# A change to a kernel

A Trainium2 kernel in raw Bass. Each change is traced through the code before it is run; then its result is given, and at the end why.

## The inputs

From the reference program:

~~~python
kernel_name = 'mk_flamingo_gated_d4_seqx_r8_4550b6'
~~~

The reference program's inputs, by name, type and shape:

~~~text
x: float32 [64, 64, 128]
ctx_1024: float32 [64, 64, 128]
fside_Bx16xSxS2_0: float32 [64, 16, 64, 64]
fside_SxS2_0: float32 [64, 64]
mask_Bx1xSxS2_ik1: int32 [64, 1, 64, 64]
mask_BxS2_bf0: bool [64, 64]
g_xattn: float32 [4]
g_ffn: float32 [4]
L0_xattn_Wq: float32 [128, 128]
L0_xattn_bq: float32 [128]
L0_xattn_Wk: float32 [128, 128]
L0_xattn_bk: float32 [128]
L0_xattn_Wv: float32 [128, 128]
L0_xattn_bv: float32 [128]
L0_xattn_Wo: float32 [128, 128]
L0_xattn_bo: float32 [128]
L0_ffn_Wg: float32 [128, 16]
L0_ffn_w1: float32 [16, 128, 512]
L0_ffn_w2: float32 [16, 512, 128]
L1_xattn_Wq: float32 [128, 128]
L1_xattn_bq: float32 [128]
L1_xattn_Wk: float32 [128, 128]
L1_xattn_bk: float32 [128]
L1_xattn_Wv: float32 [128, 128]
L1_xattn_bv: float32 [128]
L1_xattn_Wo: float32 [128, 128]
L1_xattn_bo: float32 [128]
L1_ffn_W_fc: float32 [512, 128]
L1_ffn_ln_w: float32 [512]
L1_ffn_ln_b: float32 [512]
L1_ffn_W_proj: float32 [128, 512]
L2_xattn_W: float32 [128, 128]
L2_xattn_b: float32 [128]
L2_ffn_gate_w: float32 [128, 8]
L2_ffn_gate_b: float32 [8]
L2_ffn_w1: float32 [8, 128, 512]
L2_ffn_b1: float32 [8, 512]
L2_ffn_w2: float32 [8, 512, 128]
L2_ffn_b2: float32 [8, 128]
L2_ffn_ln_g: float32 [128]
L2_ffn_ln_b: float32 [128]
L3_xattn_Wq: float32 [128, 512]
L3_xattn_Wkv: float32 [128, 1024]
L3_xattn_null_kv: float32 [2, 64]
L3_xattn_ln_q_g: float32 [512]
L3_xattn_ln_q_b: float32 [512]
L3_xattn_ln_out_g: float32 [512]
L3_xattn_ln_out_b: float32 [512]
L3_xattn_Wout: float32 [512, 128]
L3_ffn_Wr: float32 [128, 8]
L3_ffn_W1: float32 [8, 128, 512]
L3_ffn_W3: float32 [8, 128, 512]
L3_ffn_W2: float32 [8, 512, 128]
~~~

## The kernel

This version passes the check below. Parts that the changes do not touch are left out, as marked.

~~~python
from contextlib import ExitStack
import concourse.bass as bass
from concourse import mybir
F32 = mybir.dt.float32
BF16 = mybir.dt.bfloat16
I32 = mybir.dt.int32
U32 = mybir.dt.uint32
U8 = mybir.dt.uint8
ALU = mybir.AluOpType
ACT = mybir.ActivationFunctionType
AX = mybir.AxisListType
P = 128
B, S, D = 64, 64, 128
T = B * S
NT = T // P
H16, DH = 16, 8
HALF = H16 // 2
# ... lines 18 to 32 left out
class Core:
    def __init__(self, nc, ctx):
        self.nc, self.ctx = nc, ctx
        sb = self.sb
# ... lines 37 to 39 left out
        self.rstd = sb("rstd", [P, NT])
        self.nmr = sb("nmr", [P, NT])
        self.ctxT = sb("ctxT", [P, T])
# ... lines 43 to 48 stand in the diff
            self.tables[layer, "out"] = nc.dram_tensor(f"{layer}_rows_out", (top * T, D), F32).ap()
    def sb(self, name, shape, dt=F32):
        return self.ctx.enter_context(self.nc.sbuf_tensor(name, shape, dt))
class Phase:
# ... lines 53 to 63 left out
    def sb(self, name, shape, dt=F32):
        return self.ctx.enter_context(self.nc.sbuf_tensor(f"{self.name}_{name}", shape, dt, side=self.side))
    def ps(self, name, shape, dt=F32):
        return self.psum.enter_context(self.nc.psum_tensor(f"{self.name}_{name}", shape, dt, side=self.side))
    def sem(self, name):
        self.sems.append(self.nc.alloc_semaphore(f"{self.name}_{name}"))
        return self.sems[-1]
class Part(Phase):
    def __init__(self, phase, name, side):
        self.nc, self.name, self.sems, self.side = phase.nc, name, phase.sems, side
        self.ctx = phase.ctx.enter_context(ExitStack())
        self.psum = self.ctx.enter_context(ExitStack())
    def release_psum(self):
        self.psum.close()
    def release(self):
        self.ctx.close()
class Programs:
    def __init__(self, sync, tensor, scalar, vector, gpsimd):
        self.sync, self.tensor, self.scalar, self.vector, self.gpsimd = sync, tensor, scalar, vector, gpsimd
def reused(eng, sem, value):
    if not isinstance(value, int) or value > 0:
        eng.wait_ge(sem, value)
def flat(ap):
    return ap.rearrange("b s d -> (b s) d")
def setup(nc, core, x_dram, ctx_dram, g_xattn, g_ffn):
    G = 4
    with Phase(nc, "setup") as ph:
# ... lines 91 to 93 left out
        x_in, g_in, ctx_in = ph.sem("x_in"), ph.sem("g_in"), [ph.sem("ctx_in0"), ph.sem("ctx_in1")]
        filled, ident_done = ph.sem("filled"), ph.sem("ident_done")
        turned_ready, ctxT_done = ph.sem("turned_ready"), ph.sem("ctxT_done")
        summed, gates_done = ph.sem("summed"), ph.sem("gates_done")
# ... lines 98 to 111 left out
        def _(pool):
            pool.memset(core.ident[:, :], 0.0).then_inc(filled, 1)
            pool.memset(core.ones[:, :], 1.0).then_inc(filled, 1)
            pool.wait_ge(filled, 2)
# ... lines 116 to 128 left out
        def _(act):
            act.wait_ge(g_in, 32)
            nc.scalar.activation(core.gates[:, :], g_raw[:, :], ACT.Tanh).then_inc(gates_done, 1)
# ... lines 132 to 140 left out
def statistics(nc, ph, core, name=""):
# ... lines 142 to 146 left out
    stepped, nmr_ready = ph.sem(f"{name}stepped"), ph.sem(f"{name}nmr_ready")
    def on_vector(dve):
        V = nc.vector
        at, done = slice(0, NT), 0
        even, odd = core.bn[:, at, 1], core.bn[:, at, 4]
        V.tensor_tensor(gap[:, at], even, odd, ALU.subtract).then_inc(stepped, 1)
# ... lines 153 to 155 left out
        V.scalar_tensor_tensor(out=gap[:, at], in0=gap[:, at], scalar=0.25, in1=gap[:, at], op0=ALU.mult, op1=ALU.mult).then_inc(stepped, 1)
# ... lines 157 to 171 left out
        V.scalar_tensor_tensor(out=core.nmr[:, at], in0=core.mean[:, at], scalar=-1.0, in1=core.rstd[:, at], op0=ALU.mult, op1=ALU.mult
                               ).then_inc(nmr_ready, 1)
        dve.wait_ge(nmr_ready, 1)
    return on_vector, nmr_ready
def attention16_programs(nc, core, ph, gate, w_dram, b_dram, neg_steps, side=None, fills=(), routing=None, added=None):
# ... lines 177 to 183 left out
    shift = ph.sb("shift", [P, D])
# ... lines 185 to 200 left out
    neg = ph.sb("neg", [P, NT, S])
# ... lines 202 to 206 left out
    ps_o, ps_oT, ps_y = ps_b[:, 0:18 * HALF], ps_b[:, 2 * P:3 * P], ps_b[:, 3 * P:4 * P]
# ... lines 208 to 216 left out
    s = {n: ph.sem(n) for n in names}
# ... lines 218 to 223 left out
    if routing is not None:
        r, wg_dram, cap, route_gate = routing
        router = Router(nc, ph, core, r, wg_dram, cap, cap=cap)
        own_filled = ph.sem("own_filled")
# ... lines 228 to 230 left out
    for table in fills:
# ... lines 232 to 238 left out
    def sync(sp, between=None):
        for k in range(4):
            sp.dma_start(w[:, k, :], w_dram[k]).then_inc(s["w_in"], 16)
        for k in range(3):
            sp.dma_start(bias[:, k:k + 1], b_dram[k].rearrange("(r a) -> r a", a=1)).then_inc(s["b_in"], 16)
        sp.dma_start(bo[:, :], b_dram[3].rearrange("(a r) -> a r", a=1).broadcast_to([P, D])).then_inc(s["b_in"], 16)
        neg_dma(sp)
        if routing is not None:
            router.load(sp)
        if side is not None:
            side_tiles = side.rearrange("(n b) q (g h) k -> n (b q) g (h k)", b=2, g=G)
        for t in range(NT):
            if t == SIDE and between is not None:
                between(sp)
            if side is not None:
                reused(sp, s["masked"], t - SIDE + 1)
                sp.dma_start(side_buf[:, t % SIDE, :, :], side_tiles[t, :, :, :]).then_inc(s[f"side_in{t % SIDE}"], 16)
            if 2 <= t < 2 + len(fill_parts):
                part, width = fill_parts[t - 2]
                sp.wait_ge(s["fill_ready"], 2)
                sp.wait_ge(s["masked"], t - 1)
                if routing is not None and t - 2 < own_parts:
                    sp.dma_start(part, fill_rows[:, :, 0:width]).then_inc(own_filled, 16)
                else:
                    sp.dma_start(part, fill_rows[:, :, 0:width]).then_inc(s["tables_filled"], 16)
        sp.wait_ge(s["tables_filled"], 16 * (len(fill_parts) - (own_parts if routing is not None else 0)))
    def gpsimd(pool):
        pool.memset(which[:, :], 1.0).then_inc(s["filled"], 1)
        pool.memset(vbd[:, :, :, :, :, :], 0.0).then_inc(s["filled"], 1)
# ... lines 268 to 298 left out
            pool.tensor_tensor(core.x[:, t, :], core.x[:, t, :], shift[:, :], ALU.add).then_inc(s["x_shifted"], 1)
# ... lines 300 to 329 left out
            nc.tensor.transpose(ps_x, xn[:, t % 2, :], core.ident[:, :]).then_inc(s["xnT_ps"], 1)
# ... lines 331 to 470 left out
    def vector(dve):
        V = nc.vector
# ... lines 473 to 477 left out
        dve.wait_ge(s["w_in"], 64)
# ... lines 479 to 482 left out
        V.tensor_tensor(shift[:, :], ps_y, bo[:, :], ALU.add).then_inc(s["shift_ready"], 1)
        dve.wait_ge(s["which_ready"], 2)
        V.tensor_reduce(own[:, :], which[:, :].rearrange("p (g h) -> p h g", g=G), AX.X, ALU.add).then_inc(s["own_ready"], 1)
        dve.wait_ge(s["shift_ready"], 1)
        V.tensor_scalar(shift[:, :], shift[:, :], core.gates[:, gate:gate + 1], None, ALU.mult).then_inc(s["shift_gated"], 1)
# ... lines 488 to 498 left out
        def masked(t):
# ... lines 500 to 503 left out
            if side is None:
                V.tensor_tensor(s1[:, :, :].rearrange("p g (h k) -> p g h k", k=S), scored.rearrange("p g (h k) -> p g h k", k=S),
                                neg[:, t, :].unsqueeze(1).unsqueeze(1).broadcast_to([P, G, HG, S]), ALU.add).then_inc(s["masked"], 1)
# ... lines 507 to 524 left out
        def outputs(t):
# ... lines 526 to 532 left out
            V.tensor_tensor(o[:, :].rearrange("p (h d) -> p h d", d=DH), o_ps[:, :, 0:DH],
                            rden[:, :].unsqueeze(2).broadcast_to([P, H16, DH]), ALU.mult).then_inc(s["o_ready"], 1)
        def residual(t):
            if not is_tile(t):
                return
            dve.wait_ge(s["x_shifted"], t + 1)
# ... lines 539 to 572 left out
    def psum_free(pe):
        for name in ("masked", "q_ready", "k_ready", "xnT_ready", "o_ready", "oT_ready", "x_ready"):
            pe.wait_ge(s[name], NT)
        pe.wait_ge(s["v_ready"], 2 * NT)
        pe.wait_ge(s["pT_ready"], 2 * NT)
        if routing is not None:
            for name in ("turned_ready", "lg_read", "pos_read"):
                pe.wait_ge(router.s[name], NT // 4)
    return Programs(sync, tensor, scalar, vector, gpsimd), psum_free, router.scattered if routing is not None else None
class LastCombine:
    GROUP = 4
    NG = NT // GROUP
    def __init__(self, nc, core, ph, r, out, earlier):
        self.nc, self.core, self.r, self.out = nc, core, r, out
# ... lines 587 to 591 left out
        self.x_ready, self.stored = ph.sem("x_ready"), ph.sem("stored")
    def sync(self, sp):
        tiles = self.r.rows_out.rearrange("(k n p) d -> k p n d", k=2, p=P)
        for g in range(self.NG):
            at = slice(g * self.GROUP, (g + 1) * self.GROUP)
            for k in (1, 0):
                sp.dma_start(self.got[:, k, at, :], tiles[k, :, at, :]).then_inc(self.rows_arrived[g], 16)
        x_tiles = flat(self.out).rearrange("(n p) d -> p n d", p=P)
        for g in range(self.NG):
            at = slice(g * self.GROUP, (g + 1) * self.GROUP)
            sp.wait_ge(self.x_ready, (g + 1) * self.GROUP)
            sp.dma_start(x_tiles[:, at, :], self.core.x[:, at, :]).then_inc(self.stored, 16)
        sp.wait_ge(self.stored, 16 * self.NG)
# ... lines 605 to 614 left out
    def vector(self, dve):
        for t in range(NT):
            if t % self.GROUP == 0:
                dve.wait_ge(self.rows_arrived[t // self.GROUP], self.rows_base + 32)
            dve.wait_ge(self.added, self.added_base + t + 1)
            self.nc.vector.scalar_tensor_tensor(out=self.core.x[:, t, :], in0=self.got[:, 0, t, :], scalar=self.r.weight[:, 0, t:t + 1],
                                                in1=self.core.x[:, t, :], op0=ALU.mult, op1=ALU.add).then_inc(self.x_ready, 1)
def build(nc, a, out, stop):
    with ExitStack() as ctx:
        core = Core(nc, ctx)
        setup(nc, core, a["x"], a["ctx_1024"], a["g_xattn"], a["g_ffn"])
        def neg_of_mask(ph, neg, ready):
            raw = ph.sb("mask_raw", [P, NT, S], I32)
            mask_in = ph.sem("mask_in")
# ... lines 629 to 631 left out
            def vector(dve):
                dve.wait_ge(mask_in, 16)
                nc.vector.tensor_scalar(neg[:, :, :], raw[:, :, :], 0.0, MASKED, ALU.is_equal, ALU.mult).then_inc(ready, 1)
                dve.wait_ge(ready, 1)
# ... lines 636 to 639 left out
def neg_of_side(nc, a):
    def steps(ph, neg, ready):
        pad = ph.sb("pad", [P, NT, S], U8)
        side = ph.sb("side_mask", [P, S])
        neg_in = ph.sem("neg_in")
        halved = ph.sem("halved")
# ... lines 646 to 651 left out
        def vector(dve):
            dve.wait_ge(neg_in, 64)
            nc.vector.tensor_scalar(side[:, :], side[:, :], 0.5, None, ALU.mult).then_inc(halved, 1)
            dve.wait_ge(halved, 1)
            nc.vector.scalar_tensor_tensor(out=neg[:, :, :], in0=pad[:, :, :], scalar=MASKED / 2,
                                           in1=side[:, :].unsqueeze(1).broadcast_to([P, NT, S]),
                                           op0=ALU.mult, op1=ALU.add).then_inc(ready, 1)
            dve.wait_ge(ready, 1)
        return dma, vector
    return steps
def attentions_and_experts(nc, core, a, neg_of_mask):
    with Phase(nc, "l0f") as phase:
        r = Routing(phase, core, "l0", 1, 16)
        own = Part(phase, "l0a", "left")
        first, first_psum_free, rows_sent = attention16_programs(
            nc, core, own, 0, [a[f"L0_xattn_W{c}"] for c in "qkvo"], [a[f"L0_xattn_b{c}"] for c in "qkvo"], neg_of_mask,
            fills=[core.tables[k] for k in (("l0", "in"), ("l0", "out"), ("l3", "in"), ("l3", "out"))],
            routing=(r, a["L0_ffn_Wg"], T // 16, 4))
# ... lines 670 to 675 stand in the diff
        second, _, _ = attention16_programs(
            nc, core, Part(phase, "l1a", "left"), 1, [a[f"L1_xattn_W{c}"] for c in "qkvo"], [a[f"L1_xattn_b{c}"] for c in "qkvo"],
            neg_of_side(nc, a), side=a["fside_Bx16xSxS2_0"], added=added)
# ... lines 679 to 684 stand in the diff
                all_stored(sp)
                added.load_rows(sp)
            second.sync(sp, between=load_rows)
        @block.tensor
# ... lines 689 to 696 stand in the diff
            first.scalar(act)
            expert.scalar(act)
            second.scalar(act)
# ... lines 700 to 705 stand in the diff
        def _(pool):
            first.gpsimd(pool)
            expert.gpsimd(pool)
            second.gpsimd(pool)
class Routing:
    def __init__(self, ph, core, layer, top, experts):
        self.top, self.experts = top, experts
        self.rows_in, self.rows_out = core.tables[layer, "in"], core.tables[layer, "out"]
# ... lines 714 to 717 left out
class Router:
    QUAD = 4
    def __init__(self, nc, ph, core, r, wg_dram, stride, bg_dram=None, cap=None, clamp=None):
        self.nc, self.core, self.r = nc, core, r
        self.wg_dram, self.bg_dram, self.stride, self.cap, self.clamp = wg_dram, bg_dram, stride, cap, clamp
        E, top, Q = r.experts, r.top, self.QUAD
        sb = lambda name, shape, dt=F32: ph.sb(f"rt_{name}", shape, dt)
# ... lines 725 to 729 left out
        self.before, self.ones = sb("before", [P, P]), sb("ones", [P, P])
# ... lines 731 to 755 left out
        self.s = {n: ph.sem(f"rt_{n}") for n in names}
# ... lines 757 to 770 left out
    def prepare(self, pool):
        s, E, top = self.s, self.r.experts, self.r.top
        pool.memset(self.ones[:, :], 1.0).then_inc(s["consts"], 1)
# ... lines 774 to 778 left out
        if self.allots:
            pool.iota(self.starts_i[:, :], [[SLOTS, MORE_CHUNKS]], base=0, channel_multiplier=0).then_inc(s["filled"], 1)
# ... lines 781 to 789 left out
        if self.allots:
            pool.wait_ge(s["filled"], 1)
            pool.tensor_copy(self.starts[:, :], self.starts_i[:, :]).then_inc(s["filled"], 1)
# ... lines 793 to 797 left out
    def statistics(self, dve, q, summed):
        if not self.is_quad(q):
            return
        V, core, at = self.nc.vector, self.core, self.tiles(q)
# ... lines 802 to 804 left out
        V.tensor_tensor(gap, even, odd, ALU.subtract).then_inc(self.s["step"], 1)
# ... lines 806 to 808 left out
        V.scalar_tensor_tensor(out=gap, in0=gap, scalar=0.25, in1=gap, op0=ALU.mult, op1=ALU.mult).then_inc(self.s["step"], 1)
# ... lines 810 to 818 left out
        V.scalar_tensor_tensor(out=self.nmr[:, at], in0=mean, scalar=-0.5, in1=self.rstd[:, at], op0=ALU.mult, op1=ALU.mult
                               ).then_inc(self.s["stats_ready"], 1)
# ... lines 821 to 846 left out
        s, core, at = self.s, self.core, self.tiles(q)
# ... lines 848 to 902 left out
    def logits(self, pe, q, ps):
        if not self.is_quad(q):
            return
        E = self.r.experts
# ... lines 907 to 916 left out
        V, E, at, s = self.nc.vector, self.r.experts, self.tiles(q), self.s
# ... lines 918 to 933 left out
        V, E, at, s = self.nc.vector, self.r.experts, self.tiles(q), self.s
# ... lines 935 to 985 left out
    def spots(self, dve, q, ps):
        if not self.is_quad(q) or self.cap is None:
            return
        V, E, Q, s = self.nc.vector, self.r.experts, self.QUAD, self.s
        dve.wait_ge(s["pos_ps"], q + 1)
        pos = ps[:, 0:Q * E].rearrange("p (t e) -> p t e", e=E)
        self._step(dve, V.tensor_tensor(self.over[:, :, :], pos, self.over_tokens(self.full[:, :]), ALU.is_ge))
        V.scalar_tensor_tensor(out=self.spot[:, :, :], in0=self.over[:, :, :], scalar=NOWHERE, in1=pos, op0=ALU.mult, op1=ALU.add
                               ).then_inc(s["pos_read"], 1)
# ... lines 995 to 997 left out
        V, E, Q, at, s, top = self.nc.vector, self.r.experts, self.QUAD, self.tiles(q), self.s, self.r.top
# ... lines 999 to 1032 left out
        V, E, NC, s, r = self.nc.vector, self.r.experts, MORE_CHUNKS, self.s, self.r
# ... lines 1034 to 1072 left out
        V = self.nc.vector
# ... lines 1074 to 1080 left out
        V, w = self.nc.vector, self.r.weight
# ... lines 1082 to 1088 left out
def expert_programs(nc, core, ph, r, sets, inner, w1_dram, w2_dram, act_func, w3_dram=None, b1_dram=None, b2_dram=None, dynamic=False, earlier=None, rows_by_scalar=None):
    F = w1_dram.shape[2]
    FC = F // P
    A = CHUNK // P
# ... lines 1093 to 1108 left out
    ps_y = [ph.ps(f"ps_y{k}", [P, 512]) for k in range(A)]
# ... lines 1110 to 1145 left out
    def sync(sp, rows_ready=None, behind_first=None):
        def load_set(u, k):
            if not isinstance(u, int) or u > 0:
                passed(sp, "y_ready", u * STEP + (k + 1 - BUFS) * inner)
            e = u * BUFS + k
            if dynamic:
                at = r.chunk_expert[0:1, e:e + 1] if isinstance(e, int) else r.chunk_expert[0:1, bass.ts(e, 1)]
                e = sp.value_load(at, min_val=0, max_val=r.experts - 1)
            sp.dma_start(w1[:, k, :], w1_dram[e, :, :]).then_inc(sems[f"w_in{k}"], 16)
            if w3 is not None:
                sp.dma_start(w3[:, k, :], w3_dram[e, :, :]).then_inc(sems[f"w_in{k}"], 16)
            if b1 is not None:
                sp.dma_start(b1[:, k, :], b1_dram[e, :, :]).then_inc(sems[f"w_in{k}"], 16)
            if b2 is not None:
                sp.dma_start(b2[:, k, :], b2_dram[e, :, :].broadcast_to([P, D])).then_inc(sems[f"w_in{k}"], 16)
            sp.dma_start(w2[:, k, :, :], w2_tiles[e, :, :, :]).then_inc(sems[f"w_in{k}"], 16)
        def one(u, c):
            ahead = rows_ready is not None and isinstance(u, int) and u == 0
            if ahead and c == 0:
                for k in range(BUFS):
                    load_set(u, k)
                if rows_by_scalar is None:
                    rows_ready(sp)
            if not ahead and c % inner == 0:
                load_set(u, c // inner)
            if rows_by_scalar is None:
                load_rows(sp, u, c)
            if ahead and c == STEP - 1 and behind_first is not None:
                behind_first(sp)
        run(sp, one)
# ... lines 1176 to 1190 left out
                                     ).then_inc(sems["h_ps"], 1)
# ... lines 1192 to 1195 left out
                                     ).then_inc(sems["h_ps"], 1)
# ... lines 1197 to 1231 left out
    def vector(dve):
        def copy_x(u, c):
            q = u * STEP + c
            passed(dve, "xT_ps", q + 1)
            freed(dve, "h_ps", (q - 1) * FC)
            nc.vector.tensor_copy(xT[:, c % 2, :], ps_x[:, :]).then_inc(sems["xT_ready"], 1)
        def one(u, c):
            q, k, b = u * STEP + c, c // inner, c % 2
            if w3 is not None:
                for f in range(FC):
                    passed(dve, "s_ready", q * FC + (f + 1))
                    if f == 0:
                        freed(dve, "y_ps", q - 1)
                    nc.vector.tensor_tensor(hT[:, b, f, :], sT[:, f % 2, :], ps_h[2 + f % 2][:, 0:CHUNK], ALU.mult
                                            ).then_inc(sems["h_ready"], 1)
            if not is_last(u, c):
                copy_x(*((u, c + 1) if c + 1 < STEP else (u + 1, 0)))
            if b2 is not None:
                set_arrived(dve, u, c)
            passed(dve, "y_ps", q + 1)
            freed(dve, f"stored{b}", u * (8 * A * STEP) + 16 * A * (c // 2))
            nc.vector.tensor_copy(target[:, b, :], rows[:, c % ROWS, :, D]).then_inc(sems["target_ready"], 1)
            for a in range(A):
                if b2 is not None:
                    last = nc.vector.tensor_tensor(y[:, b, a, :], ps_y[a][:, 0:D], b2[:, k, :], ALU.add)
                else:
                    last = nc.vector.tensor_copy(y[:, b, a, :], ps_y[a][:, 0:D])
            last.then_inc(sems["y_ready"], 1)
        copy_x(0, 0)
        run(dve, one)
# ... lines 1262 to 1276 left out
    def psum_free(pe):
        passed(pe, "xT_ready", sets * inner)
        passed(pe, "h_ready", sets * inner * FC)
        passed(pe, "y_ready", sets * inner)
# ... lines 1281 to 1291 left out
def slotted_programs(nc, core, ph, held, r, stride, w1_dram, w2_dram, act_func, w3_dram=None, b1_dram=None, b2_dram=None, earlier=None):
    F = w1_dram.shape[2]
    FC = F // P
    E = r.experts
# ... lines 1296 to 1311 left out
    ps_y = [ph.ps(f"ps_y{k}", [P, 512]) for k in range(2)]
# ... lines 1313 to 1334 left out
            sp.dma_start(w2[:, e * F:e * F + F], w2_dram[e, :, :]).then_inc(sems["w_in"], 16)
        if b1 is not None:
            sp.dma_start(b1[:, :].rearrange("p (e f) -> p e f", e=E), b1_dram.rearrange("e p f -> p e f")).then_inc(sems["w_in"], 16)
        if b2 is not None:
            sp.dma_start(b2[:, :], b2_dram.rearrange("e a d -> a (e d)").broadcast_to([P, E * D])).then_inc(sems["w_in"], 16)
    def sync(sp, rows_ready, allotted):
        def load_first(q, e):
            k = q % ROWS
            freed(sp, "h_ps", (q - ROWS + 1) * FC)
            sp.dma_start(w1[:, k, :], w1_dram[e, :, :]).then_inc(sems[f"in{k}"], 16)
            if w3 is not None:
                sp.dma_start(w3[:, k, :], w3_dram[e, :, :]).then_inc(sems[f"in{k}"], 16)
        for q in range(ROWS):
            load_first(q, q)
        rows_ready(sp)
        for q in range(N):
            if q == E:
                sp.wait_ge(allotted, 1)
            if q < E:
                first, e = q * stride, q
                tile = r.rows_in[first:first + SLOTS, :]
            else:
                first = sp.value_load(r.chunk_base[0:1, q - E:q - E + 1], min_val=0, max_val=E * stride - SLOTS)
                e = first // stride
                tile = r.rows_in[bass.ds(first, SLOTS), :]
            if q >= ROWS:
                load_first(q, e)
            freed(sp, "y_ready", 2 * (q - ROWS + 1))
            sp.dma_start(rows[:, q % ROWS, :], tile).then_inc(sems[f"in{q % ROWS}"], 16)
# ... lines 1364 to 1379 left out
            last.then_inc(sems["h_ps"], 1)
# ... lines 1381 to 1391 left out
        before = None
# ... lines 1393 to 1415 left out
    def vector(dve, allotted, between=None):
        chosen = {}
        def gated(q, f):
# ... lines 1419 to 1436 left out
        def stored(q):
# ... lines 1438 to 1442 left out
            if b2 is not None:
                nc.vector.tensor_tensor(y[:, q % RING, :], ps_y[q % 2][:, 0:D], b2[:, columns(chosen.pop(q), D, 0, D)], ALU.add).then_inc(sems["y_ready"], 1)
            else:
                nc.vector.tensor_copy(y[:, q % RING, :], ps_y[q % 2][:, 0:D]).then_inc(sems["y_ready"], 1)
# ... lines 1447 to 1468 left out
    def psum_free(pe):
        passed(pe, "xT_ready", per_x * N)
        passed(pe, "h_ready", N * FC)
        passed(pe, "y_ready", 2 * N)
# ... lines 1473 to 1475 left out
    return Programs(sync, tensor, scalar, vector, gpsimd), load_weights, all_stored, psum_free, (sems, end)
class FirstCombine:
    GROUP = 8
    NG = NT // GROUP
    def __init__(self, nc, core, ph, r):
        self.nc, self.core, self.r = nc, core, r
        self.got = ph.sb("got", [P, NT, D])
        self.arrived = [ph.sem(f"rows_arrived{g}") for g in range(self.NG)]
        self.m, self.half = ph.sb("moments", [P, NT, 2]), ph.sb("half", [P, self.GROUP])
        self.veps, self.minus = ph.sb("veps", [P, NT]), ph.sb("minus", [P, NT])
        self.s = {n: ph.sem(n) for n in ("added", "summed", "aggregated", "filled", "root_steps", "nmr_ready")}
# ... lines 1487 to 1506 left out
    def ready(self, pool):
        pool.memset(self.half[:, :], -0.5).then_inc(self.s["filled"], 1)
        pool.wait_ge(self.s["filled"], 1)
# ... lines 1510 to 1520 left out
class Combine:
    def __init__(self, nc, core, ph, r, norm, gate):
        self.nc, self.core, self.r, self.norm, self.gate = nc, core, r, norm, gate
# ... lines 1524 to 1531 left out
        self.s = {n: ph.sem(n) for n in (
            "lnp_in filled gated shifted scaled summed bn_ready mom_ready root_steps normed gained added "
            "xbn_ready x_mom_ready eps_ready").split()}
        self.arrived = [ph.sem(f"arrived{q}") for q in range(self.NQ)]
# ... lines 1536 to 1550 left out
    def prepare(self, pool):
        pool.memset(self.half[:, :], -0.5).then_inc(self.s["filled"], 1)
        pool.memset(self.eps_squared[:, :], LN_EPS * LN_EPS).then_inc(self.s["filled"], 1)
        pool.memset(self.eps_once[:, :], LN_EPS).then_inc(self.s["filled"], 1)
    def gain(self, dve):
        V, s = self.nc.vector, self.s
        dve.wait_ge(s["lnp_in"], 32)
        for k in range(2):
            V.tensor_scalar(self.lnp[:, k, :], self.lnp[:, k, :], self.core.gates[:, self.gate:self.gate + 1], None, ALU.mult).then_inc(s["gated"], 1)
    def shift(self, dve, q):
# ... lines 1561 to 1563 left out
        dve.wait_ge(self.s["gated"], 2)
# ... lines 1565 to 1590 left out
    def root(self, pool, q):
# ... lines 1592 to 1595 left out
        pool.wait_ge(s["filled"], 3)
# ... lines 1597 to 1608 left out
    def update(self, pool, q):
# ... lines 1610 to 1612 left out
        pool.wait_ge(s["gated"], 2)
# ... lines 1614 to 1616 left out
        pool.tensor_tensor(got, got, self.lnp[:, 0, :].unsqueeze(1).broadcast_to([P, 4, D]), ALU.mult).then_inc(s["gained"], 1)
# ... lines 1618 to 1629 left out
    def x_eps_of(self, act, t):
        if not self.is_tile(t):
            return
        act.wait_ge(self.s["filled"], 3)
# ... lines 1634 to 1656 stand in the diff
        xnT = ph.sb("xnT", [P, 2, P])
        h = ph.sb("h", [P, 2, F])
        hT = ph.sb("hT", [P, 2, F])
        bn = ph.sb("bn", [P, 2, 6])
        mv = ph.sb("mv", [P, 2, 2])
        ve = ph.sb("ve", [P, 2, 1])
        rs = ph.sb("rs", [P, 2, 1])
        ps_x = [ph.ps(f"ps_x{k}", [P, P]) for k in range(2)]
# ... lines 1665 to 1671 stand in the diff
        def for_tile(part):
            def run(t, k):
                if not isinstance(t, int) or 0 <= t < NT:
                    part(t, k)
# ... lines 1676 to 1685 stand in the diff
                n = min(step, table.shape[0] - first)
                sp.dma_start(table[first:first + n, :].rearrange("(p a) d -> p a d", p=P), empty[:, 0:n // P, :]).then_inc(s["table_filled"], 16)
                count += 1
# ... lines 1689 to 1699 stand in the diff
                reused(pool, s["x_ready"], t - 1)
# ... lines 1701 to 1707 stand in the diff
                root(t + 2, t % 2)
# ... lines 1709 to 1727 stand in the diff
                reused(pe, s["xnT_ready"], t - 1)
                nc.tensor.transpose(ps_x[k][:, :], xn[:, k, :], core.ident[:, :]).then_inc(s["xnT_ps"], 1)
            @for_tile
            def hidden(t, k):
                pe.wait_ge(s["xnT_ready"], t + 1)
                reused(pe, s["h_ready"], t - 1)
                nc.tensor.matmul(ps_h[k][:, :], xnT[:, k, :], q_fc[:, :], start=True, stop=True).then_inc(s["h_ps"], 1)
# ... lines 1735 to 1742 left out
            def project(t, k):
                pe.wait_ge(s["hT_ready"], t + 1)
                reused(pe, s["x_ready"], t - 1)
                for f in range(FC):
                    last = nc.tensor.matmul(ps_y[k][:, :], hT[:, k, f * P:(f + 1) * P], w_out[:, f, :], start=(f == 0), stop=(f == FC - 1))
# ... lines 1748 to 1755 left out
        def _(act):
            @for_tile
            def turned_x(t, k):
                act.wait_ge(s["xnT_ps"], t + 1)
                reused(act, s["h_ps"], t - 1)
                nc.scalar.copy(xnT[:, k, :], ps_x[k][:, :]).then_inc(s["xnT_ready"], 1)
            @for_tile
            def hidden(t, k):
                act.wait_ge(s["h_ps"], t + 1)
# ... lines 1765 to 1776 left out
                turned_h(t, k)
                hidden(t + 2, k)
        @block.vector
# ... lines 1780 to 1812 stand in the diff
                V.tensor_scalar(xn[:, k, :], core.x[:, t, :], core.mean[:, bass.ts(t, 1)], core.rstd[:, bass.ts(t, 1)],
                                ALU.subtract, ALU.mult).then_inc(s["xn_ready"], 1)
            @for_tile
# ... lines 1816 to 1822 stand in the diff
                reused(dve, s["rs_ready"], t - 1)
                V.tensor_scalar(ve[:, k, :], mv[:, k, 1:2], LN_EPS, None, ALU.add).then_inc(s["ve_ready"], 1)
            @for_tile
            def residual(t, k):
                dve.wait_ge(s["y_ps"], t + 1)
                dve.wait_ge(s["rs_ready"], t + 1)
                dve.wait_ge(s["x_shifted"], t + 1)
# ... lines 1830 to 1836 stand in the diff
                residual(t - 1, (t - 1) % 2)
                variance(t + 2, t % 2)
def pair_programs(nc, core, ph, gate, wT_dram, b_dram, ctx_dram, pad_dram, r, gate_w, gate_b, temp):
# ... lines 1840 to 1845 left out
    neg = ph.sb("neg", [P, NT, P])
# ... lines 1847 to 1862 left out
    s = {n: ph.sem(n) for n in ("w_in pad_in across_ready neg_ready c_ps yp_ready first_ready xn_ready xnT_ps xnT_ready p_ps "
                                "xp_ready s_ps sum_max p_ready pT_ps pT_ready o_ps den_gate x_ready summed").split()}
    cx_in = [ph.sem(f"cx_in{k}") for k in range(CX)]
# ... lines 1866 to 1868 left out
    def sync(sp):
        sp.dma_start(wT[:, :], wT_dram).then_inc(s["w_in"], 16)
        sp.dma_start(b[:, :], b_dram.rearrange("(r a) -> r a", a=1)).then_inc(s["w_in"], 16)
        src = pad_dram.rearrange("(a b) k -> a (b k)", a=1)
        sp.dma_start(pad[:, :, :, :].rearrange("p b n k -> p (b n k)"), src.broadcast_to([P, NT * P])).then_inc(s["pad_in"], 16)
        ctx_tiles = flat(ctx_dram).rearrange("(n p) d -> p n d", p=P)
        for k in range(CX):
            part = slice(k * NT // CX, (k + 1) * NT // CX)
            sp.dma_start(cx[:, part, :], ctx_tiles[:, part, :]).then_inc(cx_in[k], 16)
        router.load(sp)
    def gpsimd(pool):
# ... lines 1880 to 1885 left out
        for t in range(G, NT):
            pool.tensor_scalar(xn[:, t, :], core.x[:, t, :], core.mean[:, t:t + 1], core.rstd[:, t:t + 1],
                               ALU.subtract, ALU.mult).then_inc(s["xn_ready"], 1)
# ... lines 1889 to 1892 left out
    def tensor(pe):
        pe.wait_ge(s["w_in"], 32)
# ... lines 1895 to 1899 left out
        def turn_x(c):
# ... lines 1901 to 1904 left out
            else:
                pe.wait_ge(s["xn_ready"], c * G)
# ... lines 1907 to 1909 left out
            last.then_inc(s["xnT_ps"], 1)
        def project(c):
            if not is_step(c):
                return
            pe.wait_ge(s["xnT_ready"], c + 1)
# ... lines 1915 to 1955 left out
    def scalar(act):
        nc.scalar.preload_act_table(ACT.Exp)
        act.wait_ge(s["w_in"], 32)
        def turned_x(c):
            if not is_step(c):
                return
            act.wait_ge(s["xnT_ps"], c + 1)
            reused(act, s["p_ps"], c)
            nc.scalar.copy(xnT[:, :], ps_x[:, :]).then_inc(s["xnT_ready"], 1)
# ... lines 1965 to 2000 left out
    def vector(dve):
        V = nc.vector
# ... lines 2003 to 2014 left out
        def softmax(c):
# ... lines 2016 to 2022 left out
            V.tensor_reduce(nmx[:, :], s1[:, :, :], AX.X, ALU.max, negate=True).then_inc(s["sum_max"], 1)
        def residual(c):
# ... lines 2025 to 2029 left out
            V.tensor_scalar(rgate[:, :], rg[:, :], core.gates[:, gate:gate + 1], None, ALU.mult).then_inc(s["den_gate"], 1)
# ... lines 2031 to 2055 left out
    def psum_free(pe):
        pe.wait_ge(s["yp_ready"], NSTEP)
        pe.wait_ge(s["xnT_ready"], NSTEP)
        pe.wait_ge(s["xp_ready"], NSTEP)
        pe.wait_ge(s["sum_max"], 2 * NSTEP)
        pe.wait_ge(s["pT_ready"], NSTEP)
        pe.wait_ge(s["x_ready"], NT)
        pe.wait_ge(router.s["turned_ready"], NT // 4)
        pe.wait_ge(router.s["allotted"], 1)
# ... lines 2065 to 2068 left out
def linear_programs(nc, core, ph, before, gate, wq_dram, wkv_dram, null_kv, lnq_g, lnq_b, lno_g, lno_b, wout_dram, r, wr_dram, stride, cap, route_gate):
    HD = 64
    H = 8
    I = H * HD
    J = I // P
# ... lines 2074 to 2088 left out
    w_out = ph.sb("w_out", [P, J, D])
# ... lines 2090 to 2092 left out
    ones = ph.sb("ones", [P, P])
    shift = ph.sb("shift", [P, D])
# ... lines 2095 to 2127 left out
    ps_x, ps_y, ps_m = ps_q[:, 0:P], ps_ym[:, 0:D], ps_ym[:, D:2 * D]
# ... lines 2129 to 2211 left out
            pool.tensor_tensor(core.x[:, t, :], core.x[:, t, :], shift[:, :], ALU.add).then_inc(s["x_shifted"], 1)
# ... lines 2213 to 2257 left out
            nc.tensor.transpose(ps_x, core.x[:, t, :], core.ident[:, :]).then_inc(s["xnT_ps"], 1)
# ... lines 2259 to 2470 left out
    def vector(dve):
        V = nc.vector
# ... lines 2473 to 2488 left out
        V.scalar_tensor_tensor(out=wqg[:, :], in0=ps_q[:, :], scalar=-1.0 / D, in1=wqc[:, :], op0=ALU.mult, op1=ALU.add).then_inc(s["weights_made"], 1)
# ... lines 2490 to 2494 left out
        V.scalar_tensor_tensor(out=w_out[:, :, :], in0=ps_kv[:, 0:D].unsqueeze(1).broadcast_to([P, J, D]), scalar=-1.0 / I, in1=w_log[:, :, :],
                               op0=ALU.mult, op1=ALU.add).then_inc(s["weights_made"], 1)
# ... lines 2497 to 2499 left out
        def key_maximum(t):
# ... lines 2501 to 2504 left out
            V.tensor_reduce(nmk0[:, t % 2, :], ps_kv[:, :].rearrange("p (c k) -> p c k", k=S), AX.X, ALU.max, negate=True).then_inc(s["mk_ready"], 1)
# ... lines 2506 to 2546 left out
        def query_maximum(t):
# ... lines 2548 to 2551 left out
            V.tensor_reduce(nmq[:, :], qb[:, t % 2, :, :], AX.X, ALU.max, negate=True).then_inc(s["mq_ready"], 1)
# ... lines 2553 to 2557 left out
        def outputs(t):
# ... lines 2559 to 2562 left out
            V.tensor_tensor(o1[:, t % 2, :].rearrange("p (j h d) -> p h j d", h=2, d=HD), o_view[:, :, :, 0:HD],
                            rq[:, :, :].unsqueeze(3).broadcast_to([P, 2, J, HD]), ALU.mult).then_inc(s["o1_ready"], 1)
# ... lines 2565 to 2574 left out
        def residual(t):
# ... lines 2576 to 2579 left out
            dve.wait_ge(s["x_shifted"], t + 1)
# ... lines 2581 to 2620 left out
    def psum_free(pe):
        for name in ("xnT_ready", "qsq_ready", "qb_ready", "kc_ready", "v_ready", "cmb_ready", "kS_ready", "qT_ready", "oT_ready", "o1_ready", "x_ready"):
            pe.wait_ge(s[name], NT)
        pe.wait_ge(router.s["turned_ready"], NT // 4)
        pe.wait_ge(router.s["lg_read"], NT // 4)
        pe.wait_ge(router.s["pos_read"], NT // 4)
        pe.wait_ge(router.s["allotted"], 1)
    return Programs(None, tensor, scalar, vector, gpsimd), weights, prepare, psum_free, router.scattered, router.s["allotted"]
def pairs_to_end(nc, core, a, r2, r3, out):
    with Phase(nc, "l23") as phase:
        small = Part(phase, "l2c", "left")
        combine = Combine(nc, core, small, r2, (a["L2_ffn_ln_g"], a["L2_ffn_ln_b"]), 6)
        before = Part(phase, "l2a", "left")
# ... lines 2634 to 2637 left out
        expert, expert_weights, all_stored, psum_free, used = slotted_programs(
# ... lines 2639 to 2658 left out
        last = LastCombine(nc, core, Part(phase, "l3c", "left"), r3, out, combine)
# ... lines 2660 to 2676 left out
        def _(pe):
# ... lines 2678 to 2680 left out
            psum_free(pe)
# ... lines 2682 to 2692 left out
        def _(dve):
            pairs.vector(dve)
            combine.gain(dve)
            def shift(q):
                combine.shift(dve, q - 16)
            expert.vector(dve, allotted, between=shift)
# ... lines 2699 to 2702 left out
        def _(pool):
# ... lines 2704 to 2706 left out
            prepare(pool)
            expert.gpsimd(pool)
            attention.gpsimd(pool)
# ... lines 2710 to 2716 stand in the diff
        r = Routing(ph, core, "l2", 2, 8)
        with Phase(nc, "l3f") as ph3:
            r3 = Routing(ph3, core, "l3", 2, 8)
            pairs_to_end(nc, core, a, r, r3, out)
LAYOUT = {
    "fside_Bx16xSxS2_0": lambda a: a.transpose(0, 2, 1, 3),
    "mask_BxS2_bf0": lambda a: a.reshape(-1, 2, a.shape[1]).transpose(1, 0, 2).reshape(2, -1),
# ... lines 2724 to 2727 left out
    "L1_ffn_W_fc": lambda a: a.T,
    "L1_ffn_W_proj": lambda a: a.T,
    "L1_ffn_ln_w": lambda a: a.reshape(-1, P).T,
    "L1_ffn_ln_b": lambda a: a.reshape(-1, P).T,
# ... lines 2732 to 2734 left out
    "L2_ffn_b1": lambda a: a.reshape(a.shape[0], -1, P).transpose(0, 2, 1),
    "L2_ffn_b2": lambda a: a.reshape(a.shape[0], 1, -1),
    "L2_ffn_w2": lambda a: a.reshape(a.shape[0], -1, P, a.shape[2]).transpose(0, 2, 1, 3).reshape(a.shape[0], P, -1),
    "L3_ffn_W2": lambda a: a.reshape(a.shape[0], -1, P, a.shape[2]).transpose(0, 2, 1, 3).reshape(a.shape[0], P, -1),
}
STOP = 99
def kernel(**inputs):
# ... lines 2742 to 2747 left out
    for name, a in inputs.items():
# ... lines 2749 to 2753 left out
        aps[name] = nc.dram_tensor(f"in_{name}", a.shape, _mybir.dt.from_np(a.dtype), kind="ExternalInput").ap()
# ... lines 2755 to 2758 left out
~~~

## The check

Each version is built for the chip and then run in the instruction-level simulator with its race detector on. The run must end, and the outputs must be finite and agree with the reference within bounds. A version can fail by a data race, a semaphore race, a deadlock, NaN or inf, wrong values, a read of memory that it has not written, or a refusal by the build. The simulator fills memory that was never written with NaN and refuses most reads of bytes that still belong to an earlier tile.

## Change 1, to the kernel above

~~~diff
--- before.py
+++ after.py
@@ -43,6 +43,7 @@
         self.ident = sb("ident", [P, P])
         self.ones = sb("ones", [1, P])
         self.gates = sb("gates", [P, 8])
+        self.q_fc, self.w_out, self.w_shift = sb("q_fc", [P, 4 * P]), sb("w_out", [P, 4, D]), sb("w_shift", [P, D])
         self.tables = {}
         for layer, slots, top in (("l0", T, 1), ("l2", 8 * L2_STRIDE + CHUNK, 2), ("l3", MAX_SLOTS + FILL * P, 2)):
             self.tables[layer, "in"] = nc.dram_tensor(f"{layer}_rows_in", (slots, ROW), F32).ap()
@@ -670,6 +671,9 @@
         own.release_psum()
         part = Part(phase, "l0e", "right")
         expert, all_stored, psum_free, _ = expert_programs(nc, core, part, r, 16, 1, a["L0_ffn_w1"], a["L0_ffn_w2"], ACT.Relu)
+        ternary_part = Part(phase, "l1w", "right")
+        ternary, ternary_psum_free = ternary_weights(nc, core, ternary_part, 5, a["L1_ffn_W_fc"], a["L1_ffn_W_proj"], a["L1_ffn_ln_w"], a["L1_ffn_ln_b"])
+        ternary_part.release_psum()
         part.release_psum()
         own.release()
         added = FirstCombine(nc, core, Part(phase, "l0c", "right"), r)
@@ -679,6 +683,7 @@
         block = phase.ctx.enter_context(nc.Block())
         @block.sync
         def _(sp):
+            ternary.sync(sp)
             first.sync(sp)
             expert.sync(sp, rows_ready=rows_sent)
             def load_rows(sp):
@@ -689,8 +694,10 @@
         def _(pe):
             first.tensor(pe)
             first_psum_free(pe)
+            ternary.tensor(pe)
             expert.tensor(pe)
             psum_free(pe)
+            ternary_psum_free(pe)
             second.tensor(pe)
         @block.scalar
         def _(act):
@@ -700,6 +707,7 @@
         @block.vector
         def _(dve):
             first.vector(dve)
+            ternary.vector(dve)
             expert.vector(dve)
             second.vector(dve)
         @block.gpsimd
@@ -1634,23 +1642,78 @@
         act.wait_ge(self.s["x_mom_ready"], t + 1)
         self.nc.scalar.activation(self.eps[:, t:t + 1], self.x_moments[:, t, 1:2], ACT.Identity, scale=LN_EPS, bias=self.eps_squared[:, :]
                                   ).then_inc(self.s["eps_ready"], 1)
-def ternary_ffn(nc, core, name, gate, wfcT_dram, wprojT_dram, ln_w, ln_b, table):
+def ternary_weights(nc, core, ph, gate, wfcT_dram, wprojT_dram, ln_w, ln_b):
     F = wfcT_dram.shape[1]
     FC = F // P
+    wfc = ph.sb("wfc", [P, F])
+    wproj = ph.sb("wproj", [P, FC, D])
+    pos = ph.sb("pos", [P, F])
+    neg = ph.sb("neg", [P, F])
+    q_proj = ph.sb("q_proj", [P, FC, D])
+    lnw = ph.sb("lnw", [P, FC])
+    lnb = ph.sb("lnb", [P, FC])
+    sums = ph.sb("sums", [P, 2])
+    thr = ph.sb("thr", [P, 4])
+    ones = ph.sb("ones", [P, P])
+    ps_w = ph.ps("ps_w", [P, 512])
+    q_fc, w_out, shift = core.q_fc, core.w_out, core.w_shift
+    s = {n: ph.sem(n) for n in "w_in filled summed0 sums_ps signs quantised shift_ps shift_ready gated col_ps folded".split()}
+    def sync(sp):
+        sp.dma_start(wfc[:, :], wfcT_dram).then_inc(s["w_in"], 16)
+        sp.dma_start(wproj[:, :, :], wprojT_dram.rearrange("(f p) d -> p f d", p=P)).then_inc(s["w_in"], 16)
+        sp.dma_start(lnw[:, :], ln_w).then_inc(s["w_in"], 16)
+        sp.dma_start(lnb[:, :], ln_b).then_inc(s["w_in"], 16)
+    def tensor(pe):
+        pe.wait_ge(s["filled"], 1)
+        pe.wait_ge(s["summed0"], 2)
+        nc.tensor.matmul(ps_w[:, 0:2], ones[:, :], sums[:, :], start=True, stop=True).then_inc(s["sums_ps"], 1)
+        pe.wait_ge(s["quantised"], 3)
+        for f in range(FC):
+            last = nc.tensor.matmul(ps_w[:, P:P + D], lnb[:, f:f + 1].broadcast_to([P, P]), q_proj[:, f, :], start=(f == 0), stop=(f == FC - 1))
+        last.then_inc(s["shift_ps"], 1)
+        pe.wait_ge(s["gated"], 1)
+        for f in range(FC):
+            last = nc.tensor.matmul(ps_w[:, 2 * P:2 * P + D], ones[:, :], w_out[:, f, :], start=(f == 0), stop=(f == FC - 1))
+        last.then_inc(s["col_ps"], 1)
+    def vector(dve):
+        V = nc.vector
+        V.memset(ones[:, :], 1.0).then_inc(s["filled"], 1)
+        dve.wait_ge(s["w_in"], 64)
+        for k, w in enumerate((wfc[:, :], wproj[:, :, :].rearrange("p f d -> p (f d)"))):
+            V.tensor_reduce(sums[:, k:k + 1], w, AX.X, ALU.add, apply_absolute_value=True).then_inc(s["summed0"], 1)
+        dve.wait_ge(s["sums_ps"], 1)
+        V.tensor_scalar(thr[:, 0:2], ps_w[:, 0:2], 1.0 / (P * F), 1e-6, ALU.mult, ALU.add).then_inc(s["signs"], 1)
+        dve.wait_ge(s["signs"], 1)
+        V.tensor_scalar(thr[:, 2:4], thr[:, 0:2], -0.5, None, ALU.mult).then_inc(s["signs"], 1)
+        dve.wait_ge(s["signs"], 2)
+        V.tensor_scalar(thr[:, 0:2], thr[:, 0:2], 0.5, None, ALU.mult).then_inc(s["signs"], 1)
+        dve.wait_ge(s["signs"], 3)
+        for k, (w, q) in enumerate(((wfc[:, :], q_fc[:, :]), (wproj[:, :, :].rearrange("p f d -> p (f d)"), q_proj[:, :, :].rearrange("p f d -> p (f d)")))):
+            n = 3 + 2 * k
+            reused(dve, s["quantised"], k)
+            V.tensor_scalar(pos[:, :], w, thr[:, k:k + 1], None, ALU.is_gt).then_inc(s["signs"], 1)
+            V.tensor_scalar(neg[:, :], w, thr[:, 2 + k:3 + k], None, ALU.is_lt).then_inc(s["signs"], 1)
+            dve.wait_ge(s["signs"], n + 2)
+            V.tensor_tensor(q, pos[:, :], neg[:, :], ALU.subtract).then_inc(s["quantised"], 1)
+        dve.wait_ge(s["quantised"], 2)
+        V.tensor_tensor(w_out[:, :, :], q_proj[:, :, :], lnw[:, :].unsqueeze(2).broadcast_to([P, FC, D]), ALU.mult).then_inc(s["quantised"], 1)
+        dve.wait_ge(s["quantised"], 3)
+        V.tensor_scalar(w_out[:, :, :], w_out[:, :, :], core.gates[:, gate:gate + 1], None, ALU.mult).then_inc(s["gated"], 1)
+        dve.wait_ge(s["shift_ps"], 1)
+        V.tensor_scalar(shift[:, :], ps_w[:, P:P + D], core.gates[:, gate:gate + 1], None, ALU.mult).then_inc(s["shift_ready"], 1)
+        dve.wait_ge(s["col_ps"], 1)
+        dve.wait_ge(s["gated"], 1)
+        V.scalar_tensor_tensor(out=w_out[:, :, :], in0=ps_w[:, 2 * P:2 * P + D].unsqueeze(1).broadcast_to([P, FC, D]), scalar=-1.0 / F, in1=w_out[:, :, :],
+                               op0=ALU.mult, op1=ALU.add).then_inc(s["folded"], 1)
+    def psum_free(pe):
+        pe.wait_ge(s["folded"], 1)
+        pe.wait_ge(s["shift_ready"], 1)
+    return Programs(sync, tensor, None, vector, None), psum_free
+def ternary_ffn(nc, core, name, table):
+    F = core.q_fc.shape[1]
+    FC = F // P
     with Phase(nc, name) as ph:
-        wfc = ph.sb("wfc", [P, F])
-        wproj = ph.sb("wproj", [P, FC, D])
-        pos = ph.sb("pos", [P, F])
-        neg = ph.sb("neg", [P, F])
-        q_fc = ph.sb("q_fc", [P, F])
-        q_proj = ph.sb("q_proj", [P, FC, D])
-        w_out = ph.sb("w_out", [P, FC, D])
-        lnw = ph.sb("lnw", [P, FC])
-        lnb = ph.sb("lnb", [P, FC])
-        shift = ph.sb("shift", [P, D])
-        sums = ph.sb("sums", [P, 2])
-        thr = ph.sb("thr", [P, 4])
-        ones = ph.sb("ones", [P, P])
+        q_fc, w_out, shift = core.q_fc, core.w_out, core.w_shift
         half = ph.sb("half", [P, 1])
         empty = ph.sb("empty", [P, FILL, ROW])
         xn = ph.sb("xn", [P, 2, D])
@@ -1665,7 +1728,7 @@
         ps_h = [ph.ps(f"ps_h{k}", [P, F]) for k in range(2)]
         ps_t = [ph.ps(f"ps_t{k}", [P, F]) for k in range(2)]
         ps_y = [ph.ps(f"ps_y{k}", [P, D]) for k in range(2)]
-        s = {n: ph.sem(n) for n in ("w_in filled summed0 sums_ps signs quantised shift_ps shift_ready gated col_ps folded x_shifted xn_ready xnT_ps xnT_ready h_ps "
+        s = {n: ph.sem(n) for n in ("filled x_shifted xn_ready xnT_ps xnT_ready h_ps "
                                     "h_ready bn_ready mv_ready ve_ready rs_ready hT_ps hT_ready y_ps x_ready summed empty_ready table_filled").split()}
         root_on_vector, nmr_ready = statistics(nc, ph, core)
         block = ph.ctx.enter_context(nc.Block())
@@ -1676,10 +1739,6 @@
             return run
         @block.sync
         def _(sp):
-            sp.dma_start(wfc[:, :], wfcT_dram).then_inc(s["w_in"], 16)
-            sp.dma_start(wproj[:, :, :], wprojT_dram.rearrange("(f p) d -> p f d", p=P)).then_inc(s["w_in"], 16)
-            sp.dma_start(lnw[:, :], ln_w).then_inc(s["w_in"], 16)
-            sp.dma_start(lnb[:, :], ln_b).then_inc(s["w_in"], 16)
             sp.wait_ge(s["empty_ready"], 2)
             count, step = 0, P * FILL
             for first in range(0, table.shape[0], step):
@@ -1689,11 +1748,10 @@
             sp.wait_ge(s["table_filled"], 16 * count)
         @block.gpsimd
         def _(pool):
-            pool.memset(ones[:, :], 1.0).then_inc(s["filled"], 1)
             pool.memset(half[:, :], -0.5).then_inc(s["filled"], 1)
             pool.memset(empty[:, :, 0:D], 0.0).then_inc(s["empty_ready"], 1)
             pool.memset(empty[:, :, D:ROW], NOWHERE).then_inc(s["empty_ready"], 1)
-            pool.wait_ge(s["filled"], 2)
+            pool.wait_ge(s["filled"], 1)
             @for_tile
             def root(t, k):
                 pool.wait_ge(s["ve_ready"], t + 1)
@@ -1701,7 +1759,6 @@
                 pool.tensor_tensor(rs[:, k, :], ve[:, k, :], half[:, :], ALU.pow).then_inc(s["rs_ready"], 1)
             @for_tile
             def shifted(t, k):
-                pool.wait_ge(s["shift_ready"], 1)
                 pool.wait_ge(s["xn_ready"], t + 1)
                 pool.tensor_tensor(core.x[:, t, :], core.x[:, t, :], shift[:, :], ALU.add).then_inc(s["x_shifted"], 1)
             for t in range(-3, NT + 1):
@@ -1709,19 +1766,6 @@
                 shifted(t + 2, t % 2)
         @block.tensor
         def _(pe):
-            pe.wait_ge(s["filled"], 2)
-            pe.wait_ge(s["summed0"], 2)
-            nc.tensor.matmul(ps_y[0][:, 0:2], ones[:, :], sums[:, :], start=True, stop=True).then_inc(s["sums_ps"], 1)
-            pe.wait_ge(s["quantised"], 3)
-            for f in range(FC):
-                last = nc.tensor.matmul(ps_y[0][:, 0:D], lnb[:, f:f + 1].broadcast_to([P, P]), q_proj[:, f, :], start=(f == 0), stop=(f == FC - 1))
-            last.then_inc(s["shift_ps"], 1)
-            pe.wait_ge(s["gated"], 1)
-            for f in range(FC):
-                last = nc.tensor.matmul(ps_y[1][:, 0:D], ones[:, :], w_out[:, f, :], start=(f == 0), stop=(f == FC - 1))
-            last.then_inc(s["col_ps"], 1)
-            pe.wait_ge(s["shift_ready"], 1)
-            pe.wait_ge(s["folded"], 1)
             @for_tile
             def turn_x(t, k):
                 pe.wait_ge(s["xn_ready"], t + 1)
@@ -1780,33 +1824,6 @@
         def _(dve):
             V = nc.vector
             root_on_vector(dve)
-            dve.wait_ge(s["w_in"], 64)
-            for k, w in enumerate((wfc[:, :], wproj[:, :, :].rearrange("p f d -> p (f d)"))):
-                V.tensor_reduce(sums[:, k:k + 1], w, AX.X, ALU.add, apply_absolute_value=True).then_inc(s["summed0"], 1)
-            dve.wait_ge(s["sums_ps"], 1)
-            V.tensor_scalar(thr[:, 0:2], ps_y[0][:, 0:2], 1.0 / (P * F), 1e-6, ALU.mult, ALU.add).then_inc(s["signs"], 1)
-            dve.wait_ge(s["signs"], 1)
-            V.tensor_scalar(thr[:, 2:4], thr[:, 0:2], -0.5, None, ALU.mult).then_inc(s["signs"], 1)
-            dve.wait_ge(s["signs"], 2)
-            V.tensor_scalar(thr[:, 0:2], thr[:, 0:2], 0.5, None, ALU.mult).then_inc(s["signs"], 1)
-            dve.wait_ge(s["signs"], 3)
-            for k, (w, q) in enumerate(((wfc[:, :], q_fc[:, :]), (wproj[:, :, :].rearrange("p f d -> p (f d)"), q_proj[:, :, :].rearrange("p f d -> p (f d)")))):
-                n = 3 + 2 * k
-                reused(dve, s["quantised"], k)
-                V.tensor_scalar(pos[:, :], w, thr[:, k:k + 1], None, ALU.is_gt).then_inc(s["signs"], 1)
-                V.tensor_scalar(neg[:, :], w, thr[:, 2 + k:3 + k], None, ALU.is_lt).then_inc(s["signs"], 1)
-                dve.wait_ge(s["signs"], n + 2)
-                V.tensor_tensor(q, pos[:, :], neg[:, :], ALU.subtract).then_inc(s["quantised"], 1)
-            dve.wait_ge(s["quantised"], 2)
-            V.tensor_tensor(w_out[:, :, :], q_proj[:, :, :], lnw[:, :].unsqueeze(2).broadcast_to([P, FC, D]), ALU.mult).then_inc(s["quantised"], 1)
-            dve.wait_ge(s["quantised"], 3)
-            V.tensor_scalar(w_out[:, :, :], w_out[:, :, :], core.gates[:, gate:gate + 1], None, ALU.mult).then_inc(s["gated"], 1)
-            dve.wait_ge(s["shift_ps"], 1)
-            V.tensor_scalar(shift[:, :], ps_y[0][:, 0:D], core.gates[:, gate:gate + 1], None, ALU.mult).then_inc(s["shift_ready"], 1)
-            dve.wait_ge(s["col_ps"], 1)
-            dve.wait_ge(s["gated"], 1)
-            V.scalar_tensor_tensor(out=w_out[:, :, :], in0=ps_y[1][:, 0:D].unsqueeze(1).broadcast_to([P, FC, D]), scalar=-1.0 / F, in1=w_out[:, :, :],
-                                   op0=ALU.mult, op1=ALU.add).then_inc(s["folded"], 1)
             @for_tile
             def normalise(t, k):
                 reused(dve, s["xnT_ps"], t - 1)
@@ -1816,7 +1833,6 @@
             def variance(t, k):
                 dve.wait_ge(s["h_ready"], t + 1)
                 V.bn_stats(bn[:, k, :], h[:, k, :]).then_inc(s["bn_ready"], 1)
-                dve.wait_ge(s["w_in"], 64)
                 dve.wait_ge(s["bn_ready"], t + 1)
                 V.bn_aggr(mv[:, k, :], bn[:, k, :]).then_inc(s["mv_ready"], 1)
                 dve.wait_ge(s["mv_ready"], t + 1)
@@ -1830,7 +1846,6 @@
                 V.scalar_tensor_tensor(out=core.x[:, t, :], in0=ps_y[k][:, :], scalar=rs[:, k, :],
                                        in1=core.x[:, t, :], op0=ALU.mult, op1=ALU.add).then_inc(s["x_ready"], 1)
                 dve.wait_ge(s["x_ready"], t + 1)
-                dve.wait_ge(s["w_in"], 64)
                 V.bn_stats(core.bn[:, t, :], core.x[:, t, :]).then_inc(s["summed"], 1)
             for t in range(-3, NT + 1):
                 normalise(t + 3, (t + 1) % 2)
@@ -2710,7 +2725,7 @@
             third.gpsimd(pool)
             last.gpsimd(pool)
 def build_rest(nc, core, a, out, stop):
-    ternary_ffn(nc, core, "l1f", 5, a["L1_ffn_W_fc"], a["L1_ffn_W_proj"], a["L1_ffn_ln_w"], a["L1_ffn_ln_b"], core.tables["l2", "in"])
+    ternary_ffn(nc, core, "l1f", core.tables["l2", "in"])
     if stop <= 4:
         return
     with Phase(nc, "l2f") as ph:
~~~

### Trace

1. Hunks in order.
 - Core gains `q_fc` [P,512], `w_out` [P,4,D], `w_shift` [P,D].
 - Phase l0f gains a Part "l1w" on the right, built by `ternary_weights`. Its PSUM is released just before the expert's.
 - sync: `ternary.sync` goes first.
 - tensor: `ternary.tensor` sits after `first_psum_free`, and `ternary_psum_free` before `second.tensor`.
 - vector: `ternary.vector` sits between first and expert.
 - `ternary_weights` holds the old weight preparation. Its scratch is now one PSUM tile `ps_w` [P,512], with slices 0:2, P:P+D and 2P:2P+D in place of `ps_y[0]` and `ps_y[1]`. The `ones` memset moves from gpsimd to vector, and `filled` is counted to 1.
 - `ternary_ffn` loses the buffers, loads, matmuls and vector steps, and several waits: `w_in`, `filled` on PE, `shift_ready`, `folded`. The pool wait on `filled` drops from 2 to 1.
 - The call in `build_rest` loses its weight arguments.

2. Space. Core grows by 2048+2048+512 = 4608 bytes per partition. l1w holds five 2 KiB tiles (`wfc`, `wproj`, `pos`, `neg`, `q_proj`), 512 bytes of `ones` and a few tiny tiles, about 10.5 KiB. The other tiles of phase l0f are mostly left out, so the sum cannot be formed. In PSUM, `ps_w` is 2 KiB, exactly one bank. The expert's tiles other than `ps_y` are not shown, so the bank total is also open. The printed lines give no refusal.

3. Stack order of the Parts. The right side pushes l0e then l1w. The releases run `ternary_part.release_psum()` then `part.release_psum()`, last in first out. l1w's SBUF is not released, so "l0c" lands beyond it. `own` is on the left and still live when l1w is allocated, so the early loads into `wfc` cannot hit first's tiles. The names carry the Part's prefix (`l1w_ones`, `l1w_neg`), so they do not clash with core's `ones`.

4. PSUM handover. Can `ps_w` lie over banks of first? PE passes `first_psum_free(pe)` before `ternary.tensor(pe)`, which waits for the readers' final counts. Can second's tiles lie over `ps_w`? `ternary_psum_free` waits `folded` 1 and `shift_ready` 1, the last vector reads of columns 2P:3P and P:2P. The thr read is earlier on the same chain. Both handovers hold.

5. Deadlock. SP only issues the four loads and goes on. DVE reaches `ternary.vector` after first.vector, adds 2 to `summed0`, and waits `sums_ps`. PE needs first's counts, which first.vector and first.scalar supply without any ternary semaphore. PE then does the sums and waits `quantised` 3. DVE supplies 1 and 2 from the loop and 3 from the multiplication by `lnw`, all before it waits on `shift_ps`. DVE raises `gated` before waiting `shift_ps`; PE raises `shift_ps` before waiting `gated`. No cycle.

6. SBUF order in `ternary_weights`. `w_in` 64 is four loads of 16, the full count. PE reads `lnb` without its own `w_in` wait, but `quantised` 3 follows DVE's `dve.wait_ge(s["w_in"], 64)`. thr: `signs` 1, 2, 3 are each waited for. Loop k=0: `signs` reaches 5, n+2 = 5. k=1: `reused(dve, s["quantised"], 1)` precedes the rewriting of `pos`, then `signs` 7 = n+2. `w_out` is scaled in place after `quantised` 3 while PE's shift matmuls read `lnb` and `q_proj`, different bytes. The fold rewrites `w_out` after `col_ps`. These are ordered.

7. PSUM order inside the one bank. First the sums: PE writes columns 0:2, DVE reads them after `sums_ps`, and PE's next write waits on `quantised` 3, which follows `signs` 1. That pair is ordered.

8. Next the shift group and the column-sum group. PE:
 - `last.then_inc(s["shift_ps"], 1)`, after writing columns 128:256;
 - `pe.wait_ge(s["gated"], 1)`;
 - four matmuls into `ps_w[:, 2 * P:2 * P + D]`, columns 256:384.
 
 DVE:
 - the scaling of `w_out` raises `gated`;
 - `dve.wait_ge(s["shift_ps"], 1)`;
 - `V.tensor_scalar(shift[:, :], ps_w[:, P:P + D], ...)`.
 
 Does anything order the DVE read of 128:256 against PE's writes to 256:384? `gated` is raised by the instruction before the read, not by the read. PE does not wait on `shift_ready` until `psum_free`, after the expert. DVE waits on `col_ps` only after issuing the read. The two are unordered.

9. Do they meet in one bank? `ps_w` is 512 fp32 columns, 2048 bytes, which is one bank if aligned, as a 2 KiB bank-sized tile. Columns 128:256 are bytes 512 to 1023 and columns 256:384 are bytes 1024 to 1535, on the same 128 partitions. The Trainium skill's PSUM page says that a TensorE write and a VectorE read on one bank and quadrant at once raise PSUM_COLLISION even at disjoint columns, and that nothing arbitrates. In the removed code the shift was in `ps_y[0]` and the column sums in `ps_y[1]`, separate tiles; the merge into one tile is new.

10. Is the overlap likely? Both start at about the same moment. If `gated` is already up when the shift group ends, PE goes straight to the column matmuls as DVE starts its read. The scaling is one pass over 512 elements, while PE has four fp32 matmuls to run from the same `quantised` 3, so `gated` plausibly comes first. If instead it comes late, DVE's read is issued right after it and meets the same matmuls.

11. A further hazard at that place: `start=True` of the column group clears written-bits over the whole bank, but not data, and the shift group is already finished. No value is lost by that clear.

12. `ternary_ffn` after removal. `q_fc`, `w_out` and `shift` now come from core, written in phase l0f. How a phase closes is left out, but core.x passes between phases the same way. PE's `filled` wait covered the removed `ones`. `shift_ready` and `folded` guarded the core buffers now made earlier. Pool's `filled` 1 matches the single `half` memset; `empty_ready` remains 2. The `w_in` waits in `variance` and `residual` guarded no bytes read there. The shapes match while F = 4P, as core's `4 * P` fixes.

13. Weighing. SBUF ordering, semaphore counts and handovers close. One fault stands: DVE's read of `ps_w[:, P:P + D]` and PE's matmuls into `ps_w[:, 2 * P:2 * P + D]` share a bank with no semaphore between. The bytes are disjoint, so a detector that compares only bytes would stay silent; a check of bank conflicts would report it. The forecast is a PSUM bank conflict, ahead of a space refusal that the printed lines cannot settle.

Verdict before the run: it fails with a data race (chance of passing: 35 in 100).

### Result

The version failed with a data race.

~~~text
PsumBankConflict: PSUM bank conflict (core 0): DVE READ(l1w_ps_w) and the earlier PE WRITE(l1w_ps_w) both use PSUM bank 0, partitions 0-31, and nothing orders them: the earlier instruction is PE instruction #1434 and engine DVE is only synchronized with PE instructions through #1430.
Prior Instruction I-2783 :  PE Matmult out=[dt.float32@l1w_ps_w_set+256:[[512, 128], [1, 128]]] in=[dt.float32@w_out_set+384:[[512, 128], [1, 128]], dt.float32@l1w_ones_set:[[128, 128], [1, 128]]] start_tensor_calc=False stop_tensor_calc=True tile_size=(128, 128) tile_position=(0, 0)  update:S[l1w_col_ps]++1
Current Instruction I-7788 : DVE TensorScalarPtr wait:S[l1w_shift_ps]>=1 out=[dt.float32@w_shift_set:[[128, 128], [1, 128]]] in=[dt.float32@l1w_ps_w_set+128:[[512, 128], [1, 128]], dt.float32@gates_set+5:[[8, 128], [1, 1]]] op0=AluOpType.mult reverse0=False op1=AluOpType.bypass reverse1=False apply_transpose=False is_tensor_scalar_addr=False is_scalar_tensor_tensor=False is_tensor_tensor_scan=False negate_second_output=False  update:S[l1w_shift_ready]++1
~~~

## Trying a fix

Steps 8 and 9 found this fault: the DVE read of `l1w_ps_w` at +128 (I-7788) and PE's column matmul at +256 (I-2783, #1434) share bank 0, while DVE's `l1w_shift_ps` wait covers PE only through #1430. PE must wait for `shift_ready` before the column matmuls.

~~~diff
--- before.py
+++ after.py
@@ -1673,4 +1673,5 @@
         last.then_inc(s["shift_ps"], 1)
         pe.wait_ge(s["gated"], 1)
+        pe.wait_ge(s["shift_ready"], 1)
         for f in range(FC):
             last = nc.tensor.matmul(ps_w[:, 2 * P:2 * P + D], ones[:, :], w_out[:, f, :], start=(f == 0), stop=(f == FC - 1))
~~~

`shift_ready` is raised by the read itself, so every column matmul now follows it. No cycle arises: DVE needs only `shift_ps` for that read, which PE raises before the new wait, and DVE waits on `col_ps` afterwards. The other uses of `ps_w` are already ordered by `sums_ps`, `quantised`, `shift_ps`, `col_ps` and `folded`. The patch adds no buffer and no increment. The remaining risk is a second fault in the expert or in a later phase that this conflict hid. Chance of passing: 88 in 100.

The patched version passed the check.

The run confirms that one added wait clears the conflict and that no later fault was hidden behind it in the simulator; the patched version was not run on a chip. The wait cures the fault and gives up only the overlap of that read with the column matmuls. A PSUM tile in another bank for the column sums would be another place to mend, if a bank is free.

## Why change 1 failed

The deciding rule is the Trainium skill's PSUM page: two engines must not use one bank and quadrant at once, disjoint columns included. Before the change the shift product lay in `ps_y[0]` and the column sums in `ps_y[1]`, separate tiles. The same wait was missing there, and the check reported no bank conflict between them. A chip would be harmed whenever the two overlap: PSUM_COLLISION, and mostly wrong data in the read that yields `shift`. The failing version was not run on a chip either.

The trace in hindsight. The forecast was right, by the real cause. Steps 8 and 9 decided it: `gated` is raised "by the instruction before the read, not by the read", and both slices lie in one bank.

Step 2 left SBUF and PSUM space open because tiles are left out; the result settles that, since the build went through and the patched version allocates nothing more. Step 10's timing was a guess and was not needed. Step 3 (the order of the Parts) and step 12 (how a phase closes) rested partly on left-out lines; the patched version's pass supports both in the simulator. Step 13's doubt about a detector comparing only bytes is settled: this one compares banks.

To carry over. When PSUM tiles in separate banks are merged into slices of one bank, check that any two accesses by different engines to the same quadrants of that bank are ordered, directly or through a chain of semaphores; disjoint columns do not suffice.
